# A change to a kernel

A Trainium2 kernel in raw Bass. Each change is traced through the code before it is run; then its result is given, and at the end why.

## The inputs

From the reference program:

~~~python
kernel_name = 'mk_gnn_preln_d2_gnn_r64_dba9a5'
~~~

The reference program's inputs, by name, type and shape:

~~~text
x: float32 [100000, 16]
src: int32 [50000]
dst: int32 [50000]
edge_attr_16: float32 [50000, 16]
edge_attr_8: float32 [50000, 8]
L0_gnn_W1: float32 [8, 64]
L0_gnn_b1: float32 [64]
L0_gnn_W2: float32 [64, 256]
L0_gnn_b2: float32 [256]
L0_gnn_root: float32 [16, 16]
L0_gnn_bias: float32 [16]
L0_gnn_ln_w: float32 [16]
L0_gnn_ln_b: float32 [16]
L1_gnn_W_msg: float32 [16, 256]
L1_gnn_b_msg: float32 [256]
L1_gnn_W_attn: float32 [16, 256]
L1_gnn_b_attn: float32 [256]
~~~

## The kernel

This version passes the check below. Parts that the changes do not touch are left out, as marked.

~~~python
from contextlib import ExitStack
import concourse.bass as bass
from concourse import mybir
F32 = mybir.dt.float32
I32 = mybir.dt.int32
BF16 = mybir.dt.bfloat16
ALU = mybir.AluOpType
ACT = mybir.ActivationFunctionType
X = mybir.AxisListType.X
N = 100000
E = 50000
C = 16
P = 125
T = E // P
CT = 8
CE = CT * P
NCH = T // CT
NP = N // P
NS = NP // NCH
W = C * C
HID = 64
K8 = 8
ENDS = 2 * T
EP = 100
EG = ENDS // EP
SPLITC = E // 8 // (NCH // 2)
NB = 10
NN = NP // NB
EPS = 1e-5
SKIP = float(1 << 20)
BIG = 3.0e38
LINKS1 = 52
STEPS = NCH * 4
class Chain:
    def __init__(self, sem):
        self.sem, self.count, self.loop = sem, 0, None
    def next(self):
        self.count += 1
        if self.loop is None:
            return self.count
        i, first, per = self.loop
        return i * per + (self.count - first * per)
    def enter(self, i, first, per):
        self.loop = (i, first, per)
        self.start = self.count
    def leave(self, times):
        per = self.loop[2]
        assert self.count - self.start == per, (self.count, self.start, per)
        self.count = self.start + times * per
        self.loop = None
def gnn_kernel(nc, x, src_cols, dst, dst_cols, ends, end_cols, ea16T, ea8T, W1, b1, W2, b2, root, bias, ln_w, ln_b,
               Wm, bm, Wa, ba, ident, fold, out, part=2):
    agg_tab = nc.dram_tensor("agg_tab", [N, C + 1], F32, kind="Internal").ap()
    ft_tab = nc.dram_tensor("ft_tab", [N, C], F32, kind="Internal").ap()
    x1_tab = nc.dram_tensor("x1_tab", [N, C], F32, kind="Internal").ap()
    stack_tab = nc.dram_tensor("stack_tab", [6 * C, E], BF16, kind="Internal").ap()
    flag_tab = nc.dram_tensor("flag_tab", [E], F32, kind="Internal").ap()
    row_tab = nc.dram_tensor("row_tab", [4, T, 2, W], F32, kind="Internal").ap()
    with ExitStack() as ctx:
        def sb(name, shape, dt=F32):
            return ctx.enter_context(nc.sbuf_tensor(name, shape, dt))
        def sem(name):
            return ctx.enter_context(nc.semaphore(name))
        def sem2(name):
            return [sem(f"{name}_even"), sem(f"{name}_odd")]
        hb = sb("hb", [P, NP * C])
        ident_sb = sb("ident_sb", [128, 128])
        fold_sb = sb("fold_sb", [128, C])
# ... lines 69 to 73 left out
        ones_row = sb("ones_row", [1, P])
        lnw_sb = sb("lnw_sb", [P, C])
        lnb_sb = sb("lnb_sb", [P, C])
        wf_sb = sb("wf_sb", [C + 1, 2 * W])
# ... lines 78 to 86 left out
        ARENA = 27400
        arena = sb("arena", [128, ARENA])
        place = [0]
        def carve(rows, cols, dt=F32):
            words = cols if dt != BF16 else cols // 2
            a = arena[0:rows, place[0]:place[0] + words]
            place[0] += words
            assert place[0] <= ARENA, place[0]
            return a if dt == F32 else a.bitcast(dt)
        rr = carve(P, NP * C)
        base = place[0]
        xin = [carve(P, (CT + NS) * C).rearrange("p (t c) -> p t c", c=C) for _ in range(2)]
# ... lines 99 to 111 left out
        hT = carve(128, 2 * P).rearrange("p (g e) -> p g e", g=2)
        spx = carve(128, SPLITC)
        spr = carve(128, SPLITC)
        spb = carve(128, 3 * SPLITC, BF16).rearrange("p (k n) -> p k n", k=3)
        end_seg = carve(EP, EG * (C + 1)).rearrange("p (g c) -> p g c", g=EG)
        cen = carve(128, C)
        top0 = place[0]
        place[0] = 0
        d_i = carve(P, T, I32)
        d_next = carve(P, T, I32)
        d_first = carve(P, T, I32)
        d_last = carve(P, T, I32)
        c1, c2, c3, c4 = (carve(P, T) for _ in range(4))
        dn = carve(100, 500, I32)
        dq = carve(100, 500)
        e_b = carve(128, ENDS, I32)
        e_c = carve(EP, EG, I32)
        e_n = carve(EP, EG, I32)
        e_1 = carve(EP, EG)
        e_2 = carve(EP, EG)
        assert place[0] <= base
        place[0] = top0
        zero = carve(P, NP * (C + 1) // 8)
        place[0] = base
        ag = [carve(P, NN * (C + 1)).rearrange("p (n c) -> p n c", n=NN) for _ in range(2)]
        xn = [carve(P, NN * C).rearrange("p (n c) -> p n c", n=NN) for _ in range(2)]
        nt = carve(P, NN * C).rearrange("p (n c) -> p n c", n=NN)
        nq = carve(P, NN * C).rearrange("p (n c) -> p n c", n=NN)
        nz = [carve(P, NN * C).rearrange("p (n c) -> p n c", n=NN) for _ in range(2)]
        ns = [carve(P, NN * C).rearrange("p (n c) -> p n c", n=NN) for _ in range(1)]
        nst = carve(P, 6 * NN).rearrange("p (k n) -> p k n", k=6)
        place[0] = 0
        src1 = [carve(P, CT, I32) for _ in range(2)]
        rows1 = [carve(P, CT * C).rearrange("p (t c) -> p t c", c=C) for _ in range(2)]
        h1 = [carve(P, CT * C).rearrange("p (t c) -> p t c", c=C) for _ in range(2)]
        sq1 = carve(P, CT * C).rearrange("p (t c) -> p t c", c=C)
        st1 = carve(P, 4 * CT).rearrange("p (k t) -> p k t", k=4)
        stk = [carve(6 * C + 3, CE, BF16) for _ in range(2)]
        flg = [carve(128, CE) for _ in range(2)]
        dsb = [carve(P, CE, I32) for _ in range(2)]
        dc1 = [carve(P, 2 * CT).rearrange("p (k t) -> p k t", k=2) for _ in range(2)]
        sc1 = [carve(P, CT, I32) for _ in range(2)]
        base1 = place[0]
        Sm = [carve(P, CT * P).rearrange("p (t e) -> p t e", t=CT) for _ in range(2)]
        Lm = [carve(P, CT * P).rearrange("p (t e) -> p t e", t=CT) for _ in range(2)]
        En = [carve(P, 4 * W).rearrange("p (t m w) -> p t m w", t=2, m=2) for _ in range(8)]
        Mx = [carve(128, 4 * P).rearrange("p (h e) -> p h e", h=2) for _ in range(2)]
        MT = [carve(P, 2 * W).rearrange("p (t w) -> p t w", t=2) for _ in range(2)]
        dd = [carve(P, 2 * W).rearrange("p (t w) -> p t w", t=2) for _ in range(2)]
        ex = [carve(P, 2 * W).rearrange("p (t w) -> p t w", t=2) for _ in range(2)]
        lnd = [carve(P, 2 * W).rearrange("p (t w) -> p t w", t=2) for _ in range(2)]
        Rd = [carve(P, 2 * W).rearrange("p (t w) -> p t w", t=2) for _ in range(2)]
        at = carve(P, 2 * W).rearrange("p (t w) -> p t w", t=2)
        wv = [carve(P, 2 * W).rearrange("p (t w) -> p t w", t=2) for _ in range(2)]
        arow = [carve(2, 2 * W) for _ in range(2)]
        vr = [carve(P, 2 * C).rearrange("p (t c) -> p t c", t=2) for _ in range(2)]
# ... lines 168 to 178 left out
        place[0] = base1
        fin = [carve(P, NN * C) for _ in range(3)]
        bank = [ctx.enter_context(nc.psum_tensor(f"bank{i}", [128, 512], F32)) for i in range(8)]
        s_const = sem("s_const")
# ... lines 183 to 198 left out
        s_wf = sem("s_wf")
        l0_x = sem2("l0_x")
        l0_in = sem2("l0_in")
        l0_got = sem2("l0_got")
        l0_z = sem("l0_z")
        l0_h = sem("l0_h")
        l0_w = sem("l0_w")
        l0_prod = sem("l0_prod")
        l0_hx = sem("l0_hx")
        l0_ht = sem("l0_ht")
        l0_htc = sem("l0_htc")
        l0_root = sem("l0_root")
        l0_rootc = sem("l0_rootc")
        l0_msg = sem("l0_msg")
        l0_seg = sem("l0_seg")
        l0_segc = sem("l0_segc")
        l0_sc = sem("l0_sc")
        l0_put = sem2("l0_put")
        l0_gate = sem("l0_gate")
        sp_in = sem("sp_in")
        sp_done = sem("sp_done")
        sp_out = sem("sp_out")
        l0_run = sem("l0_run")
        l0_runT = sem("l0_runT")
        l0_runc = sem("l0_runc")
        l0_end = sem("l0_end")
        n_in = sem2("n_in")
        n_sq = sem("n_sq")
        n_sqd = sem("n_sqd")
        n_z = sem("n_z")
        n_silu = sem("n_silu")
        n_x1 = sem("n_x1")
        n_out = sem("n_out")
        l1_in = sem2("l1_in")
        l1_got = sem2("l1_got")
        l1_gate = sem("l1_gate")
        l1_sp = sem("l1_sp")
        l1_ones = sem("l1_ones")
        l1_pre = sem("l1_pre")
        l1_A = sem("l1_A")
        l1_e = sem("l1_e")
        l1_T = sem("l1_T")
        l1_M = sem("l1_M")
        l1_MT = sem("l1_MT")
        l1_MTc = sem("l1_MTc")
        l1_B = sem("l1_B")
        l1_d = sem("l1_d")
        l1_ex = sem("l1_ex")
        l1_D = sem("l1_D")
        l1_ln = sem("l1_ln")
        l1_R = sem("l1_R")
        l1_w = sem("l1_w")
        l1_F = sem("l1_F")
        l1_idx = sem2("l1_idx")
        l1_sc = sem("l1_sc")
        l1_S = sem("l1_S")
        l1_L = sem("l1_L")
        l1_ac = sem("l1_ac")
        l1_rowd = sem2("l1_rowd")
        l1_rowl = sem2("l1_rowl")
        l1_rowa = sem2("l1_rowa")
        b_in = sem("b_in")
        b_row = sem("b_row")
        b_T = sem("b_T")
        b_Tc = sem("b_Tc")
        l1_Fc = sem("l1_Fc")
        l1_put = sem2("l1_put")
        b_d = sem("b_d")
        b_x = sem("b_x")
# ... lines 268 to 274 left out
        def wait_pos(eng, s, value):
            if not (isinstance(value, int) and value <= 0):
                eng.wait_ge(s, value)
        def valid(i, k):
            return not isinstance(i, int) or 0 <= 8 * i + k < STEPS
        def run_slots(eng, slot, chain=None, links=0):
            turns = STEPS // 8
            for k in range(16):
# ... lines 283 to 294 left out
        def both(a):
            return a.rearrange("p (t w) -> p t w", t=2)
        block = ctx.enter_context(nc.Block())
        def bcast_rows(ap, rows, cols):
            return ap.rearrange("(a n) -> a n", a=1).broadcast_to([rows, cols])
        x_part = x.rearrange("(p n) c -> p (n c)", p=P)
        @block.sync
        def _(sp):
            def load(i, b):
# ... lines 304 to 307 left out
                sp.dma_start(xin[b][:, CT:, :].rearrange("p t c -> p (t c)"),
                             x_part[:, bass.ds(c * NS * C, NS * C)]).then_inc(l0_x[b], 16)
                if not (isinstance(i, int) and i == 0):
                    sp.wait_ge(l0_msg, c - 1)
# ... lines 312 to 318 left out
                                 ).then_inc(sp_in, 16)
            load(0, 0)
            for dst_ap, src_ap in (
                (d_i, dst_cols), (d_first, bcast_rows(dst_cols[0, :], P, T)),
                (d_last, bcast_rows(dst_cols[P - 1, :], P, T)), (dn, dst.rearrange("(p n) -> p n", p=100)),
                (e_b, bcast_rows(ends[0:ENDS], 128, ENDS)), (e_c, end_cols[0:EP, :]),
                (e_n, end_cols[EP:2 * EP, :]),
            ):
                sp.dma_start(dst_ap, src_ap).then_inc(s_dload, 16)
            sp.wait_ge(s_pad, 1)
            sp.dma_start(d_next[0:P - 1, :], dst_cols[1:P, :]).then_inc(s_dload, 16)
            for dst_ap, src_ap in (
                (w1_sb[:, :], W1), (b1_sb[:, :], b1.rearrange("(h a) -> h a", a=1)), (w2_sb[0:HID, :], W2),
                (w2_sb[HID:HID + 1, :], b2.rearrange("(a n) -> a n", a=1)), (lnb_sb[:, :], bcast_rows(ln_b, P, C)),
                (ident_sb[:, :], ident),
            ):
                sp.dma_start(dst_ap, src_ap).then_inc(s_const, 16)
            load(0, 1)
            with sp.Fori(1, NCH // 2) as i:
                load(i, 0)
                load(i, 1)
            sp.wait_ge(l0_put[0], 128 * (NCH // 2))
            sp.wait_ge(l0_put[1], 128 * (NCH // 2))
            sp.wait_ge(l0_end, 16 * EG)
            sp.wait_ge(l0_rootc, NCH)
            sp.wait_ge(sp_out, 96 * (NCH // 2))
            for k in range(NB):
                if k >= 2:
                    sp.wait_ge(n_x1, k - 1)
                sp.dma_start(ag[k % 2].rearrange("p n c -> p (n c)"),
                             agg_tab.rearrange("(p n) c -> p (n c)", p=P)[:, k * NN * (C + 1):(k + 1) * NN * (C + 1)]
                             ).then_inc(n_in[k % 2], 16)
                sp.dma_start(xn[k % 2].rearrange("p n c -> p (n c)"), x_part[:, k * NN * C:(k + 1) * NN * C]
                             ).then_inc(n_in[k % 2], 16)
            if part == 1:
                return
            sp.wait_ge(n_x1, NB)
            sp.wait_ge(n_out, 16 * NB)
            def load1(i, k):
                c, b = 2 * i + k // 4, (k % 8) // 4
                wait_pos(sp, l1_A, 8 * (c - 1))
                sp.sem_inc(l1_sp, 1)
                wait_pos(sp, l1_M, 4 * (c - 1))
                sp.sem_inc(l1_sp, 1)
                sp.dma_start(stk[b][0:6 * C, :], stack_tab[:, bass.ds(c * CE, CE)]).then_inc(l1_in[b], 16)
                sp.dma_start(flg[b], bcast_rows(flag_tab[bass.ds(c * CE, CE)], 128, CE)).then_inc(l1_in[b], 16)
                sp.dma_start(dsb[b], bcast_rows(dst[bass.ds(c * CE, CE)], P, CE)).then_inc(l1_in[b], 16)
            def load_idx(i, k):
                c, b = 2 * i + k // 4, (k % 8) // 4
                wait_pos(sp, l1_pre, c - 1)
                sp.sem_inc(l1_sp, 1)
                sp.dma_start(src1[b], src_cols[:, bass.ds(c * CT, CT)]).then_inc(l1_idx[b], 16)
            def rows_of(m, i, k):
                return row_tab[m, bass.ds(16 * i + 2 * k, 2), :, :].rearrange("t q w -> q t w")
            def slot(i, k):
                if k % 4 == 1 and valid(i, k + 3):
                    load1(i, k + 3)
                if k % 4 == 2 and valid(i, k + 6):
                    load_idx(i, k + 6)
                if valid(i, k - 3):
# ... lines 379 to 407 left out
            sp.wait_ge(b_put, 16 * EG)
            for k in range(NB + 2):
                if k < NB:
                    if k >= 3:
                        sp.wait_ge(f_out[k % 3], 16 * (k // 3))
                    sp.dma_start(fin[k % 3], ft_tab.rearrange("(p n) c -> p (n c)", p=P)[:, k * NN * C:(k + 1) * NN * C]
                                 ).then_inc(f_in[k % 3], 16)
                if k >= 2:
                    j = k - 2
                    sp.wait_ge(f_sum, j + 1)
                    sp.dma_start(out.rearrange("(p n) c -> p (n c)", p=P)[:, j * NN * C:(j + 1) * NN * C], fin[j % 3]
                                 ).then_inc(f_out[j % 3], 16)
            for k in range(3):
                sp.wait_ge(f_out[k], 16 * len(range(k, NB, 3)))
        @block.gpsimd
        def _(pool):
            pool.memset(root_sb[:, :], 0.0).then_inc(s_root0, 1)
            pool.memset(zero, 0.0).then_inc(s_zero, 1)
            def gather(i, b):
                pool.wait_ge(l0_x[b], 32 * (i + 1))
                pool.sem_inc(l0_gate, 1)
                for t in range(CT):
                    pool.indirect_dma_start(out=xin[b][:, t, :], out_offset=None, in_=x,
                                            in_offset=bass.IndirectOffsetOnAxis(ap=src0[b][:, t:t + 1], axis=0)
                                            ).then_inc(l0_got[b], 16)
            def scatter(i, b):
                pool.wait_ge(s_zeroed, 128)
                pool.wait_ge(l0_segc, 2 * i + b + 1)
                pool.wait_ge(l0_sc, 2 * i + b + 1)
                pool.sem_inc(l0_gate, 1)
                for t in range(CT):
                    pool.indirect_dma_start(out=agg_tab, out_offset=bass.IndirectOffsetOnAxis(ap=sc0[b][:, t:t + 1], axis=0),
                                            in_=segs[b][:, t, :], in_offset=None,
                                            bounds_check=N - 1, oob_is_err=False).then_inc(l0_put[b], 16)
            gather(0, 0)
            gather(0, 1)
            with pool.Fori(1, NCH // 2) as i:
                gather(i, 0)
                scatter(i - 1, 0)
                gather(i, 1)
                scatter(i - 1, 1)
            scatter(NCH // 2 - 1, 0)
            scatter(NCH // 2 - 1, 1)
            pool.wait_ge(l0_runc, 1)
            for g in range(EG):
                pool.indirect_dma_start(out=agg_tab, out_offset=bass.IndirectOffsetOnAxis(ap=idx_e[:, g:g + 1], axis=0),
                                        in_=end_seg[:, g, :], in_offset=None,
                                        bounds_check=N - 1, oob_is_err=False).then_inc(l0_end, 16)
            for k in range(NB):
                pool.wait_ge(n_silu, k + 1)
                pool.wait_ge(n_in[k % 2], 32 * (k // 2 + 1))
                pool.tensor_tensor(hb[:, k * NN * C:(k + 1) * NN * C], ns[0].rearrange("p n c -> p (n c)"),
                                   xn[k % 2].rearrange("p n c -> p (n c)"), ALU.add).then_inc(n_x1, 1)
            if part == 1:
                return
            pool.wait_ge(s_zeroed_ft, 128)
            pool.wait_ge(n_out, 16 * NB)
            def gather1(i, d):
                b = d % 2
                pool.wait_ge(l1_idx[b], 16 * (i + d // 2 + 1))
                wait_pos(pool, l1_pre, 2 * i + d - 1)
                pool.sem_inc(l1_gate, 1)
                for t in range(CT):
                    pool.indirect_dma_start(out=rows1[b][:, t, :], out_offset=None, in_=x1_tab,
                                            in_offset=bass.IndirectOffsetOnAxis(ap=src1[b][:, t:t + 1], axis=0)
                                            ).then_inc(l1_got[b], 16)
            def scatter1(i, d):
                b = d % 2
                pool.wait_ge(l1_Fc, 2 * i + d + 1)
                pool.wait_ge(l1_sc, 2 * i + d + 1)
                pool.sem_inc(l1_gate, 1)
                for t in range(CT):
                    pool.indirect_dma_start(out=ft_tab, out_offset=bass.IndirectOffsetOnAxis(ap=sc1[b][:, t:t + 1], axis=0),
                                            in_=fts[b][:, t, :], in_offset=None,
                                            bounds_check=N - 1, oob_is_err=False).then_inc(l1_put[b], 16)
            for c in range(3):
                gather1(0, c)
            with pool.Fori(1, NCH // 2 - 1) as i:
                gather1(i, 1)
                scatter1(i, -2)
# ... lines 488 to 490 left out
            for c in range(NCH - 4, NCH):
                scatter1(0, c)
            pool.wait_ge(b_fc, 1)
            for g in range(EG):
                pool.indirect_dma_start(out=ft_tab, out_offset=bass.IndirectOffsetOnAxis(ap=idx_e[:, g:g + 1], axis=0),
                                        in_=end_ft[:, g, :], in_offset=None,
                                        bounds_check=N - 1, oob_is_err=False).then_inc(b_put, 16)
        @block.tensor
# ... lines 499 to 501 left out
            def weights(i, b, s):
                c = 2 * i + b
                if not (isinstance(i, int) and i == 0 and b == 0 and s < 2):
                    pe.wait_ge(l0_prod, 4 * c + s - 1)
                for k in range(2):
                    t = 2 * s + k
                    ins = pe.matmul(bank[s % 2][0:P, k * W:(k + 1) * W], hid[b][:, t * P:(t + 1) * P], w2_sb[:, :],
                                    start=True, stop=True)
                ins.then_inc(l0_w, 1)
            def hidden(i, d):
                b, c = d % 2, 2 * i + d
                pe.wait_ge(l0_in[b], 32 * (i + d // 2 + 1))
                wait_pos(pe, l0_h, c)
                for k in range(2):
                    ins = pe.matmul(bank[2 + k][0:HID, 0:CE // 2], w1_sb[:, :], ea8[b][:, k * CE // 2:(k + 1) * CE // 2],
                                    start=True, stop=True)
                ins.then_inc(l0_z, 1)
# ... lines 519 to 570 left out
            def edge_weights(i, k):
                b, s = (k % 8) // 4, k % 4
                n = 8 * i + k
                if s == 0:
                    if isinstance(i, int):
                        pe.wait_ge(l1_in[b], 48 * (n // 8 + 1))
                    else:
                        pe.wait_ge(l1_in[b], 48 * (i + k // 8 + 1))
                for t in range(2):
                    wait_pos(pe, l1_e, 2 * n + t - 1)
                    pe.matmul(bank[t][0:P, :], stk[b][:, (2 * s + t) * P:(2 * s + t + 1) * P], wstack[:, :],
                              start=True, stop=True).then_inc(l1_A, 1)
# ... lines 583 to 652 left out
        def _(act):
            def clear(tab, w, zeroed):
                eighth = NP * w // 8
                for k in range(8):
                    act.dma_start(tab.rearrange("(p n) c -> p (n c)", p=P)[:, k * eighth:(k + 1) * eighth],
                                  zero[:, 0:eighth]).then_inc(zeroed, 16)
# ... lines 659 to 661 left out
            act.dma_start(bias_row[0:1, :].rearrange("a (n c) -> a n c", c=C),
                          bias.rearrange("(a b n) -> a b n", a=1, b=1).broadcast_to([1, 8, C])).then_inc(s_rootl, 16)
            act.wait_ge(s_zero, 1)
            clear(agg_tab, C + 1, s_zeroed)
            for dst_ap, src_ap in (
                (lnw_sb[:, :], bcast_rows(ln_w, P, C)), (fold_sb[:, :], fold), (wf_sb[0:C, 0:W], Wm),
                (wf_sb[0:C, W:2 * W], Wa), (wf_sb[C:C + 1, 0:W], bm.rearrange("(a n) -> a n", a=1)),
                (wf_sb[C:C + 1, W:2 * W], ba.rearrange("(a n) -> a n", a=1)),
# ... lines 670 to 676 left out
            def hidden(i, d):
                b, c = d % 2, 2 * i + d
                act.wait_ge(l0_z, c + 1)
                wait_pos(act, l0_w, 4 * (c - 1))
                for k in range(2):
                    ins = nc.scalar.activation(hid[b][0:HID, k * CE // 2:(k + 1) * CE // 2],
                                               bank[2 + k][0:HID, 0:CE // 2], ACT.Silu, bias=b1_sb[:, 0:1])
                ins.then_inc(l0_h, 1)
            def chunk(i, b, last=False):
# ... lines 686 to 692 left out
                act.wait_ge(l0_root, c + 1)
                nc.scalar.activation(rr[:, bass.ds(c * NS * C, NS * C)], bank[5][0:P, 0:NS * C],
                                     ACT.Copy).then_inc(l0_rootc, 1)
                act.wait_ge(l0_seg, c + 1)
                if not (isinstance(i, int) and i == 0):
                    act.wait_ge(l0_put[b], 128 * i)
                nc.scalar.activation(bound0[:, bass.ds(c * 2 * CT, 2 * CT)], bank[7][0:C + 1, 0:2 * CT], ACT.Copy)
                nc.scalar.activation(segs[b].rearrange("p t c -> p (t c)"), bank[6][0:P, 0:CT * (C + 1)],
                                     ACT.Copy).then_inc(l0_segc, 1)
                if b == 1:
                    act.wait_ge(sp_done, i + 1)
                    for j, k in enumerate((0, 0, 1, 1, 0, 2)):
                        act.dma_start(stack_tab[j * C:(j + 1) * C, :].rearrange("c (b n) -> (c b) n", b=8)
                                      [:, bass.ds(i * SPLITC, SPLITC)], spb[:, k, :]).then_inc(sp_out, 16)
            hidden(0, 0)
            chunk(0, 0)
            chunk(0, 1)
            clear(ft_tab, C, s_zeroed_ft)
            act.wait_ge(s_wsplit, 1)
            for j, k in enumerate((0, 1, 0, 1, 2, 0)):
                act.dma_start(wstack[j * C:(j + 1) * C, :], wpart[0:C, k, :]).then_inc(s_wstack, 16)
            for k in range(3):
                act.dma_start(wstack[6 * C + k:6 * C + k + 1, :], wpart[C:C + 1, k, :]).then_inc(s_wstack, 16)
            with act.Fori(1, NCH // 2 - 1) as i:
                chunk(i, 0)
                chunk(i, 1)
            chunk(NCH // 2 - 1, 0)
            chunk(NCH // 2 - 1, 1, last=True)
            act.wait_ge(l0_runT, 1)
            nc.scalar.activation(end_seg.rearrange("p g c -> p (g c)"), bank[6][0:EP, 0:EG * (C + 1)],
                                 ACT.Copy).then_inc(l0_runc, 1)
            for k in range(NB):
                act.wait_ge(n_sq, k + 1)
                nc.scalar.activation(nq, nt, ACT.Square).then_inc(n_sqd, 1)
                act.wait_ge(n_z, k + 1)
                if k:
                    act.wait_ge(n_x1, k)
                nc.scalar.activation(ns[0], nz[k % 2], ACT.Silu).then_inc(n_silu, 1)
                if k:
                    act.dma_start(x1_tab.rearrange("(p n) c -> p (n c)", p=P)[:, (k - 1) * NN * C:k * NN * C],
                                  hb[:, (k - 1) * NN * C:k * NN * C]).then_inc(n_out, 16)
            act.wait_ge(n_x1, NB)
            act.dma_start(x1_tab.rearrange("(p n) c -> p (n c)", p=P)[:, (NB - 1) * NN * C:],
                          hb[:, (NB - 1) * NN * C:]).then_inc(n_out, 16)
            if part == 1:
                act.dma_start(out.rearrange("(p n) c -> p (n c)", p=P), hb[:, :]).then_inc(n_out, 16)
                act.wait_ge(n_out, 16 * (NB + 1))
            if part == 1:
                return
            act.preload_act_table_set("natural_log_exp_and_others")
            def slot(i, k):
                if k == 0:
                    act.preload_act_table_set("natural_log_exp_and_others")
                if valid(i, k - 4):
                    n, q = 8 * i + k - 4, k % 2
                    act.wait_ge(l1_D, n + 1)
                    wait_pos(act, l1_rowl[q], 8 * (n - k % 2))
                    wait_pos(act, l1_w, n - 1)
                    nc.scalar.activation(lnd[q], both(bank[5][0:P, :]), ACT.Ln).then_inc(l1_ln, 1)
                    act.wait_ge(l1_ln, n + 1)
                    nc.scalar.activation(Rd[q], lnd[q], ACT.Exp, scale=-1.0).then_inc(l1_R, 1)
                if valid(i, k - 2):
                    n, q = 8 * i + k - 2, k % 2
                    act.wait_ge(l1_MT, n + 1)
                    wait_pos(act, l1_B, n - 1)
                    nc.scalar.activation(MT[q], both(bank[3][0:P, :]), ACT.Copy).then_inc(l1_MTc, 1)
                if k % 4 == 1 and valid(i, k - 1):
# ... lines 760 to 796 left out
        def _(dve):
            ch = Chain(s_dve)
            V = nc.vector
            def link(ins):
                ins.then_inc(s_dve, 1)
                dve.wait_ge(s_dve, ch.next())
            def rstd(y, v, t, total):
                link(V.tensor_scalar(v, total, 1.0 / C, EPS, ALU.mult, ALU.add))
                link(V.tensor_scalar(y.bitcast(I32), v.bitcast(I32), -0.5, 1597463007.0, ALU.mult, ALU.add))
                for _ in range(3):
                    link(V.scalar_tensor_tensor(t, y, -0.5, v, ALU.mult, ALU.mult))
                    link(V.tensor_tensor(t, t, y, ALU.mult))
                    link(V.scalar_tensor_tensor(y, t, 1.5, y, ALU.add, ALU.mult))
            def wide(a, rows):
                return a.rearrange("p (n a) -> p n a", a=1).broadcast_to([P, rows, C])
            V.memset(d_next, -1).then_inc(s_pad, 1)
            for b in range(2):
# ... lines 814 to 825 left out
            link(V.scalar_tensor_tensor(c4, c1, -SKIP, c3, ALU.add, ALU.mult))
            link(V.tensor_scalar(col_i.rearrange("p c t -> p (c t)"), c4, SKIP, None, ALU.add))
            V.memset(same_e[:, 0:1], 0.0)
            V.memset(live_e[:, :], 1.0)
# ... lines 830 to 835 left out
            link(V.scalar_tensor_tensor(e_2, e_2, -SKIP, e_1, ALU.add, ALU.mult))
            link(V.tensor_scalar(idx_e[:, :], e_2, SKIP, None, ALU.add))
            V.memset(dq.rearrange("p (t e) -> p t e", e=P)[:, :, 0:1], 0.0)
            d3 = dn.rearrange("p (t e) -> p t e", e=P)
            link(V.tensor_tensor(dq.rearrange("p (t e) -> p t e", e=P)[:, :, 1:], d3[:, :, 1:], d3[:, :, :-1],
                                 ALU.is_equal))
            link(V.tensor_scalar(dq, dq, 2.0, -1.0, ALU.mult, ALU.add))
            V.tensor_scalar(dq, dq, BIG, None, ALU.mult).then_inc(s_flag, 1)
            V.memset(sc0[0], 0).then_inc(s_cols, 1)
            def centre(a, rows, groups, nth):
                m = cen[0:rows, 0:groups]
                a3 = a.rearrange("p (g o) -> p g o", o=C)
                link(V.tensor_reduce(m, a3, X, ALU.add))
                V.scalar_tensor_tensor(a3, m.rearrange("p (g a) -> p g a", a=1).broadcast_to([rows, groups, C]),
                                       -1.0 / C, a3, ALU.mult, ALU.add).then_inc(s_rootok, 1)
                dve.wait_ge(s_rootok, nth)
# ... lines 852 to 856 left out
            R = CT + NS
            def layernorm(xi):
                tot, v, y, t = (st[:, k, :] for k in range(4))
                link(V.tensor_reduce(tot, xi, X, ALU.add))
                link(V.scalar_tensor_tensor(xi, wide(tot, R), -1.0 / C, xi, ALU.mult, ALU.add))
                link(V.tensor_tensor(sq, xi, xi, ALU.mult))
                link(V.tensor_reduce(tot, sq, X, ALU.add))
                rstd(y, v, t, tot)
                return y
            def chunk(i, b):
# ... lines 867 to 870 left out
                if not (isinstance(i, int) and i == 0 and b == 0):
                    dve.wait_ge(l0_ht, c)
                V.scalar_tensor_tensor(hx, xin[b], 0.0, wide(y, R), ALU.max, ALU.mult).then_inc(l0_hx, 1)
                dve.wait_ge(l0_hx, c + 1)
                V.tensor_tensor(hb[:, bass.ds(c * NS * C, NS * C)].rearrange("p (n c) -> p n c", c=C), hx[:, CT:, :],
                                lnb_sb[:, :].rearrange("p (a c) -> p a c", a=1).broadcast_to([P, NS, C]), ALU.add)
                link(V.tensor_copy(dc0, col_f[:, bass.ds(c, 1), 0, :].rearrange("p a t -> p (a t)")))
                if not (isinstance(i, int) and i == 0):
                    dve.wait_ge(l0_seg, c - 1)
                dve.wait_ge(l0_in[b], 32 * (i + 1))
                V.tensor_tensor(S0[b], dstb[b].rearrange("p (t e) -> p t e", e=P),
                                dc0.rearrange("p (t a) -> p t a", a=1).broadcast_to([P, CT, P]), ALU.is_equal)
                for s in range(4):
                    dve.wait_ge(l0_w, 4 * c + s + 1)
                    V.tensor_tensor(prod[s % 2].rearrange("p (r o) -> p r o", o=C),
                                    bank[s % 2][0:P, :].rearrange("p (r o) -> p r o", o=C),
                                    hx[:, 2 * s:2 * s + 2, :].rearrange("p t (c a) -> p (t c) a", a=1)
                                    .broadcast_to([P, 2 * C, C]), ALU.mult).then_inc(l0_prod, 1)
                    dve.wait_ge(l0_prod, 4 * c + s + 1)
                    ins = V.tensor_reduce(msg[b][:, 2 * s:2 * s + 2, 0:C],
# ... lines 891 to 897 left out
                    if not (isinstance(i, int) and i == 0):
                        dve.wait_ge(sp_out, 96 * i)
                    link(V.tensor_copy(spb[:, 0, :], spx))
                    link(V.tensor_tensor(spr, spx, spb[:, 0, :], ALU.subtract))
                    link(V.tensor_copy(spb[:, 1, :], spr))
                    link(V.tensor_tensor(spr, spr, spb[:, 1, :], ALU.subtract))
                    V.tensor_copy(spb[:, 2, :], spr).then_inc(sp_done, 1)
            before = ch.count
            chunk(0, 0)
            chunk(0, 1)
            per = ch.count - before
            dve.wait_ge(s_wf, 16 * 6)
            link(V.tensor_copy(wpart[:, 0, :], wf_sb[:, :]))
            link(V.tensor_tensor(wres[:, :], wf_sb[:, :], wpart[:, 0, :], ALU.subtract))
            link(V.tensor_copy(wpart[:, 1, :], wres[:, :]))
            link(V.tensor_tensor(wres[:, :], wres[:, :], wpart[:, 1, :], ALU.subtract))
            V.tensor_copy(wpart[:, 2, :], wres[:, :]).then_inc(s_wsplit, 1)
            with dve.Fori(1, NCH // 2) as i:
                ch.enter(i, 1, per)
                chunk(i, 0)
                chunk(i, 1)
            ch.leave(NCH // 2 - 1)
            dve.wait_ge(l0_segc, NCH)
            link(V.tensor_tensor(bound0[:, :], bound0[:, :], live_e[0:C + 1, :], ALU.mult))
            V.tensor_tensor_scan(bound0[:, :], same_e[0:C + 1, :], bound0[:, :], 0.0, ALU.mult, ALU.add
                                 ).then_inc(l0_run, 1)
            for k in range(NB):
                a, z = ag[k % 2], nz[k % 2]
                tot, v, y, t, cnt, rc = (nst[:, j, :] for j in range(6))
                dve.wait_ge(n_in[k % 2], 32 * (k // 2 + 1))
                link(V.tensor_scalar(cnt, a[:, :, C:C + 1].rearrange("p n a -> p (n a)"), 1.0, None, ALU.max))
                link(V.reciprocal(rc, cnt))
                link(V.tensor_tensor(nt, a[:, :, 0:C], wide(rc, NN), ALU.mult))
                link(V.tensor_tensor(nt, nt, rr[:, k * NN * C:(k + 1) * NN * C].rearrange("p (n c) -> p n c", c=C),
                                     ALU.add))
                link(V.tensor_reduce(tot, nt, X, ALU.add))
                link(V.tensor_scalar(tot, tot, -1.0 / C, None, ALU.mult))
                V.tensor_tensor(nt, nt, wide(tot, NN), ALU.add).then_inc(n_sq, 1)
                dve.wait_ge(n_sqd, k + 1)
                link(V.tensor_reduce(tot, nq, X, ALU.add))
                rstd(y, v, t, tot)
                link(V.tensor_tensor(nt, nt, wide(y, NN), ALU.mult))
                link(V.tensor_tensor(nt, nt, lnw_sb[:, :].rearrange("p (a c) -> p a c", a=1)
                                     .broadcast_to([P, NN, C]), ALU.mult))
                if k >= 2:
                    dve.wait_ge(n_silu, k - 1)
                V.tensor_tensor(z, nt, hb[:, k * NN * C:(k + 1) * NN * C].rearrange("p (n c) -> p n c", c=C),
                                ALU.add).then_inc(n_z, 1)
                dve.wait_ge(n_z, k + 1)
            if part == 1:
                return
            dve.wait_ge(n_x1, NB)
            for b in range(2):
                ins = V.memset(stk[b][6 * C:6 * C + 3, :], 1.0)
            ins.then_inc(l1_ones, 1)
            def prelude(i, b):
                c = 2 * i + b
                xi = rows1[b]
                dve.wait_ge(l1_got[b], 128 * (i + 1))
                tot, v, y, t = (st1[:, j, :] for j in range(4))
                link(V.tensor_reduce(tot, xi, X, ALU.add))
                link(V.tensor_scalar(tot, tot, -1.0 / C, None, ALU.mult))
                link(V.tensor_tensor(xi, xi, wide(tot, CT), ALU.add))
                link(V.tensor_tensor(sq1, xi, xi, ALU.mult))
                link(V.tensor_reduce(tot, sq1, X, ALU.add))
                rstd(y, v, t, tot)
                link(V.tensor_tensor(sq1, xi, wide(y, CT), ALU.mult))
                wait_pos(dve, l1_L, c - 1)
                V.tensor_scalar(h1[b], sq1, 0.0, None, ALU.max).then_inc(l1_pre, 1)
                link(V.tensor_copy(dc1[b], col_f[:, bass.ds(c, 1), :, :].rearrange("p a k t -> p (a k) t")))
            def same_segment(i, b):
                c = 2 * i + b
                wait_pos(dve, l1_F, 4 * (c - 1))
                V.tensor_tensor(Sm[b], dsb[b].rearrange("p (t e) -> p t e", e=P),
                                dc1[b][:, 0, :].rearrange("p (t a) -> p t a", a=1).broadcast_to([P, CT, P]),
                                ALU.is_equal).then_inc(l1_S, 1)
            def slot(i, k):
                if valid(i, k) and k % 4 == 0:
                    prelude(i, k // 4)
                if valid(i, k):
                    n, b, s = 8 * i + k, k // 4, k % 4
                    wait_pos(dve, l1_rowd[k % 2], 16 * (n - 6 - k % 2))
                    for t in range(2):
                        dve.wait_ge(l1_A, 2 * n + t + 1)
                        V.tensor_tensor(En[k % 8][:, t, :, :].rearrange("p m (i o) -> p m i o", o=C),
                                        bank[t][0:P, :].rearrange("p (m i o) -> p m i o", m=2, o=C),
                                        h1[b][:, 2 * s + t, :].rearrange("p (m i o) -> p m i o", m=1, o=1)
                                        .broadcast_to([P, 2, C, C]), ALU.mult).then_inc(l1_e, 1)
                if valid(i, k) and k % 4 == 1:
                    same_segment(i, k // 4)
# ... lines 988 to 1019 left out
            link(V.tensor_scalar(bm_sf, same_e[:, :], 2.0, -1.0, ALU.mult, ALU.add))
            V.tensor_scalar(bm_nf, bm_nf, BIG, None, ALU.mult)
            V.memset(bm_c[:, :, 0:1], 0.0)
            link(V.tensor_scalar(bm_sf, bm_sf, BIG, None, ALU.mult))
            for h in range(2):
                link(V.tensor_tensor(bm_m[:, h, :], bound1[:, 0, h, :], bm_nf, ALU.min))
                link(V.tensor_tensor_scan(bm_x[:, h, :], bm_sf, bm_m[:, h, :], 0.0, ALU.min, ALU.max))
                link(V.tensor_tensor(bm_c[:, h, 1:], bm_x[:, h, :-1], bm_x[:, h, 1:], ALU.subtract))
                link(V.tensor_scalar(bm_c[:, h, :], bm_c[:, h, :], 0.0, None, ALU.min))
                ins = V.tensor_tensor(bm_w[:, h, :], bm_m[:, h, :], bm_x[:, h, :], ALU.subtract)
            ins.then_inc(b_d, 1)
# ... lines 1031 to 1039 left out
            ins.then_inc(b_q, 1)
            for k in range(NB):
                dve.wait_ge(f_in[k % 3], 16 * (k // 3 + 1))
                V.tensor_tensor(fin[k % 3], fin[k % 3], hb[:, k * NN * C:(k + 1) * NN * C], ALU.add).then_inc(f_sum, 1)
_OUTS = [((N, C), 'float32')]
PART = 2
def kernel(**inputs):
# ... lines 1047 to 1054 left out
    sent = {
# ... lines 1056 to 1063 left out
        "fold": _np.tile(_np.eye(C, dtype=_np.float32), (8, 1)),
    }
    arrays, args = {}, []
    for name, value in sent.items():
        value = _np.ascontiguousarray(value)
        arrays[f"in_{name}_dram"] = value
        args.append(nc.dram_tensor(f"in_{name}_dram", value.shape, _mybir.dt.from_np(value.dtype),
                                   kind="ExternalInput").ap())
    for i, (shape, dtype) in enumerate(_OUTS):
        args.append(nc.dram_tensor(f"out_{i}_dram", shape, _mybir.dt.from_np(_np.dtype(dtype)),
# ... lines 1074 to 1078 left out
~~~

## The check

Each version is built for the chip and then run in the instruction-level simulator with its race detector on. The run must end, and the outputs must be finite and agree with the reference within bounds. A version can fail by a data race, a semaphore race, a deadlock, NaN or inf, wrong values, a read of memory that it has not written, or a refusal by the build. The simulator fills memory that was never written with NaN and refuses most reads of bytes that still belong to an earlier tile.

## Change 1, to the kernel above

~~~diff
--- before.py
+++ after.py
@@ -135,10 +135,9 @@
         place[0] = base
         ag = [carve(P, NN * (C + 1)).rearrange("p (n c) -> p n c", n=NN) for _ in range(2)]
         xn = [carve(P, NN * C).rearrange("p (n c) -> p n c", n=NN) for _ in range(2)]
-        nt = carve(P, NN * C).rearrange("p (n c) -> p n c", n=NN)
+        nt = [carve(P, NN * C).rearrange("p (n c) -> p n c", n=NN) for _ in range(3)]
         nq = carve(P, NN * C).rearrange("p (n c) -> p n c", n=NN)
-        nz = [carve(P, NN * C).rearrange("p (n c) -> p n c", n=NN) for _ in range(2)]
-        ns = [carve(P, NN * C).rearrange("p (n c) -> p n c", n=NN) for _ in range(1)]
+        ns = [carve(P, NN * C) for _ in range(2)]
         nst = carve(P, 6 * NN).rearrange("p (k n) -> p k n", k=6)
         place[0] = 0
         src1 = [carve(P, CT, I32) for _ in range(2)]
@@ -223,8 +222,11 @@
         l0_runc = sem("l0_runc")
         l0_end = sem("l0_end")
         n_in = sem2("n_in")
+        n_xin = sem2("n_xin")
+        n_row = sem("n_row")
         n_sq = sem("n_sq")
-        n_sqd = sem("n_sqd")
+        n_y = sem("n_y")
+        n_w = sem("n_w")
         n_z = sem("n_z")
         n_silu = sem("n_silu")
         n_x1 = sem("n_x1")
@@ -342,14 +344,19 @@
             sp.wait_ge(l0_end, 16 * EG)
             sp.wait_ge(l0_rootc, NCH)
             sp.wait_ge(sp_out, 96 * (NCH // 2))
-            for k in range(NB):
-                if k >= 2:
-                    sp.wait_ge(n_x1, k - 1)
-                sp.dma_start(ag[k % 2].rearrange("p n c -> p (n c)"),
-                             agg_tab.rearrange("(p n) c -> p (n c)", p=P)[:, k * NN * (C + 1):(k + 1) * NN * (C + 1)]
-                             ).then_inc(n_in[k % 2], 16)
-                sp.dma_start(xn[k % 2].rearrange("p n c -> p (n c)"), x_part[:, k * NN * C:(k + 1) * NN * C]
-                             ).then_inc(n_in[k % 2], 16)
+            for k in range(NB + 1):
+                if k < NB:
+                    if k >= 2:
+                        sp.wait_ge(n_row, k - 1)
+                    sp.dma_start(ag[k % 2].rearrange("p n c -> p (n c)"),
+                                 agg_tab.rearrange("(p n) c -> p (n c)", p=P)
+                                 [:, k * NN * (C + 1):(k + 1) * NN * (C + 1)]).then_inc(n_in[k % 2], 16)
+                if k:
+                    j = k - 1
+                    if j >= 2:
+                        sp.wait_ge(n_x1, j - 1)
+                    sp.dma_start(xn[j % 2].rearrange("p n c -> p (n c)"), x_part[:, j * NN * C:(j + 1) * NN * C]
+                                 ).then_inc(n_xin[j % 2], 16)
             if part == 1:
                 return
             sp.wait_ge(n_x1, NB)
@@ -453,11 +460,24 @@
                 pool.indirect_dma_start(out=agg_tab, out_offset=bass.IndirectOffsetOnAxis(ap=idx_e[:, g:g + 1], axis=0),
                                         in_=end_seg[:, g, :], in_offset=None,
                                         bounds_check=N - 1, oob_is_err=False).then_inc(l0_end, 16)
+            def weigh(k):
+                r = nt[k % 3]
+                pool.wait_ge(n_y, k + 1)
+                pool.tensor_tensor(r, r, lnw_sb[:, :].rearrange("p (a c) -> p a c", a=1).broadcast_to([P, NN, C]),
+                                   ALU.mult).then_inc(n_w, 1)
+                pool.wait_ge(n_w, k + 1)
+                pool.tensor_tensor(r, r, hb[:, k * NN * C:(k + 1) * NN * C].rearrange("p (n c) -> p n c", c=C),
+                                   ALU.add).then_inc(n_z, 1)
+            def residual(k):
+                pool.wait_ge(n_silu, k + 1)
+                pool.wait_ge(n_xin[k % 2], 16 * (k // 2 + 1))
+                pool.tensor_tensor(hb[:, k * NN * C:(k + 1) * NN * C], ns[k % 2],
+                                   xn[k % 2].rearrange("p n c -> p (n c)"), ALU.add).then_inc(n_x1, 1)
             for k in range(NB):
-                pool.wait_ge(n_silu, k + 1)
-                pool.wait_ge(n_in[k % 2], 32 * (k // 2 + 1))
-                pool.tensor_tensor(hb[:, k * NN * C:(k + 1) * NN * C], ns[0].rearrange("p n c -> p (n c)"),
-                                   xn[k % 2].rearrange("p n c -> p (n c)"), ALU.add).then_inc(n_x1, 1)
+                weigh(k)
+                if k:
+                    residual(k - 1)
+            residual(NB - 1)
             if part == 1:
                 return
             pool.wait_ge(s_zeroed_ft, 128)
@@ -721,16 +741,22 @@
             act.wait_ge(l0_runT, 1)
             nc.scalar.activation(end_seg.rearrange("p g c -> p (g c)"), bank[6][0:EP, 0:EG * (C + 1)],
                                  ACT.Copy).then_inc(l0_runc, 1)
-            for k in range(NB):
-                act.wait_ge(n_sq, k + 1)
-                nc.scalar.activation(nq, nt, ACT.Square).then_inc(n_sqd, 1)
-                act.wait_ge(n_z, k + 1)
+            for k in range(NB + 1):
+                if k < NB:
+                    act.wait_ge(n_row, k + 1)
+                    if k:
+                        act.wait_ge(n_y, k)
+                    nc.scalar.activation(nq, nt[k % 3], ACT.Square).then_inc(n_sq, 1)
                 if k:
-                    act.wait_ge(n_x1, k)
-                nc.scalar.activation(ns[0], nz[k % 2], ACT.Silu).then_inc(n_silu, 1)
-                if k:
-                    act.dma_start(x1_tab.rearrange("(p n) c -> p (n c)", p=P)[:, (k - 1) * NN * C:k * NN * C],
-                                  hb[:, (k - 1) * NN * C:k * NN * C]).then_inc(n_out, 16)
+                    act.wait_ge(n_z, k)
+                    if k >= 3:
+                        act.wait_ge(n_x1, k - 2)
+                    nc.scalar.activation(ns[(k - 1) % 2], nt[(k - 1) % 3].rearrange("p n c -> p (n c)"),
+                                         ACT.Silu).then_inc(n_silu, 1)
+                if k >= 2:
+                    act.wait_ge(n_x1, k - 1)
+                    act.dma_start(x1_tab.rearrange("(p n) c -> p (n c)", p=P)[:, (k - 2) * NN * C:(k - 1) * NN * C],
+                                  hb[:, (k - 2) * NN * C:(k - 1) * NN * C]).then_inc(n_out, 16)
             act.wait_ge(n_x1, NB)
             act.dma_start(x1_tab.rearrange("(p n) c -> p (n c)", p=P)[:, (NB - 1) * NN * C:],
                           hb[:, (NB - 1) * NN * C:]).then_inc(n_out, 16)
@@ -921,29 +947,28 @@
             link(V.tensor_tensor(bound0[:, :], bound0[:, :], live_e[0:C + 1, :], ALU.mult))
             V.tensor_tensor_scan(bound0[:, :], same_e[0:C + 1, :], bound0[:, :], 0.0, ALU.mult, ALU.add
                                  ).then_inc(l0_run, 1)
-            for k in range(NB):
-                a, z = ag[k % 2], nz[k % 2]
-                tot, v, y, t, cnt, rc = (nst[:, j, :] for j in range(6))
-                dve.wait_ge(n_in[k % 2], 32 * (k // 2 + 1))
+            cnt, rc, tot, v, y, t = (nst[:, j, :] for j in range(6))
+            def mean_and_root(k):
+                a, r = ag[k % 2], nt[k % 3]
+                dve.wait_ge(n_in[k % 2], 16 * (k // 2 + 1))
                 link(V.tensor_scalar(cnt, a[:, :, C:C + 1].rearrange("p n a -> p (n a)"), 1.0, None, ALU.max))
                 link(V.reciprocal(rc, cnt))
-                link(V.tensor_tensor(nt, a[:, :, 0:C], wide(rc, NN), ALU.mult))
-                link(V.tensor_tensor(nt, nt, rr[:, k * NN * C:(k + 1) * NN * C].rearrange("p (n c) -> p n c", c=C),
-                                     ALU.add))
-                link(V.tensor_reduce(tot, nt, X, ALU.add))
-                link(V.tensor_scalar(tot, tot, -1.0 / C, None, ALU.mult))
-                V.tensor_tensor(nt, nt, wide(tot, NN), ALU.add).then_inc(n_sq, 1)
-                dve.wait_ge(n_sqd, k + 1)
+                if k >= 3:
+                    dve.wait_ge(n_silu, k - 2)
+                link(V.tensor_tensor(r, a[:, :, 0:C], wide(rc, NN), ALU.mult))
+                V.tensor_tensor(r, r, rr[:, k * NN * C:(k + 1) * NN * C].rearrange("p (n c) -> p n c", c=C),
+                                ALU.add).then_inc(n_row, 1)
+            def normalise(k):
+                dve.wait_ge(n_sq, k + 1)
                 link(V.tensor_reduce(tot, nq, X, ALU.add))
                 rstd(y, v, t, tot)
-                link(V.tensor_tensor(nt, nt, wide(y, NN), ALU.mult))
-                link(V.tensor_tensor(nt, nt, lnw_sb[:, :].rearrange("p (a c) -> p a c", a=1)
-                                     .broadcast_to([P, NN, C]), ALU.mult))
-                if k >= 2:
-                    dve.wait_ge(n_silu, k - 1)
-                V.tensor_tensor(z, nt, hb[:, k * NN * C:(k + 1) * NN * C].rearrange("p (n c) -> p n c", c=C),
-                                ALU.add).then_inc(n_z, 1)
-                dve.wait_ge(n_z, k + 1)
+                V.tensor_tensor(nt[k % 3], nt[k % 3], wide(y, NN), ALU.mult).then_inc(n_y, 1)
+                dve.wait_ge(n_y, k + 1)
+            mean_and_root(0)
+            for k in range(NB):
+                if k + 1 < NB:
+                    mean_and_root(k + 1)
+                normalise(k)
             if part == 1:
                 return
             dve.wait_ge(n_x1, NB)
~~~

### Trace

1. The diff, hunk by hunk.
 - Arena: `nt` goes from one buffer to three, `nz` (two) goes, and `ns` becomes two flat buffers.
 - Semaphores: `n_sqd` goes; `n_xin`, `n_row`, `n_y`, `n_w` come.
 - SP: `ag` loads wait on `n_row`; `xn` loads trail by one trip and count on `n_xin`.
 - Pool: `weigh` and `residual` replace one add.
 - Act: the Square/Silu loop is skewed, with NB + 1 trips.
 - DVE: `mean_and_root` and `normalise` replace the loop; the reduce and subtraction of the row mean go.

2. Semaphore values, SP against DVE. `ag[k % 2]` is refilled for k = 2 after `n_row >= 1`, and `n_row` comes from the second op of `mean_and_root(0)`, whose linked predecessors read `a`. `n_in[k % 2]` gains 16 per trip, and the wait `16 * (k // 2 + 1)` gives 16, 16, 32, ..., 80 for k = 9. Trip k + 2 cannot be in flight before trip k has been read, so no increments mix. `n_xin` has the same shape, guarded by `n_x1 >= j - 1`. Counts agree.

3. Could slot reuse of `nt` go wrong? `mean_and_root(3)` writes `nt[0]` after `n_silu >= 1`, which is Silu(0), the last reader of `nt[0]`. `mean_and_root(9)` waits for 7, which is Silu(6). Between these, Square(k) waits `n_row >= k + 1`, `normalise(k)` waits `n_sq >= k + 1`, `weigh(k)` waits `n_y >= k + 1`, its second op waits `n_w`, and Silu waits `n_z`. The chain is closed.

4. `nq` and `ns`. Square(k) overwrites `nq` after `n_y >= k`, which follows the reduce of trip k - 1. Silu(j) writes `ns[j % 2]`; at k = 3, j = 2, the wait `n_x1 >= 1` covers residual(0), which read `ns[0]`. For j = 9, k = 10, the wait is 8, which covers residual(7). Both hold.

5. Could the skew deadlock? SP trip 3 waits `n_x1 >= 1`: residual(0) sits behind weigh(1), which needs normalise(1), which follows mean_and_root(2), whose `ag` was issued in SP trip 2. SP trip 4 waits `n_x1 >= 2`, needing normalise(2) behind mean_and_root(3); `ag` 3 was issued in trip 3, and its wait `n_silu >= 1` needs Act trip 1, which needs `n_row` 2 and `n_y` 1. The final trip is `xn` 9 after `n_x1 >= 8`. No cycle appears.

6. Does dropping the mean subtraction change the values? The kernel has `centre(a, rows, groups, nth)`, which removes the mean over 16 outputs, and `cen` is `[128, C]`, wide enough for the 16 groups of `w2_sb`. If W2 with b2, root and bias are centred, the aggregate and `rr` are both mean-free, and dividing by `cnt` keeps that. The calls are in left-out lines 852 to 856, so this is plausible but not shown. It stays a small risk of wrong values.

7. Operands. `pool.tensor_tensor` takes SBUF only, `ns[k % 2]` and `hb` are both `[P, 1280]`, and Silu gets two flat operands. Legal. Pool now reads `lnw_sb` and `hb`; `n_y` comes from DVE, which wrote `hb` itself and uses the constants earlier. The constant wait, DVE's `dve.wait_ge(s_wf, 16 * 6)`, is printed; the line that increments `s_wf` is not.

8. Arena total, in words. NN = 80 and NN * C = 1280; base = 12800 after `rr`. `ag` 2720 ends at 15520, `xn` 2560 at 18080, `nt` 3840 at 21920, `nq` at 23200, `ns` 2560 at 25760, `nst` 480 at 26240. This is under 27400, so the assert holds. The old end was 24960. The phase is therefore 1280 words longer; what lies in 24960..26240 from before?

9. `zero` is carved at `top0` with 800 * 17 / 8 = 1700 words. Its assert demands top0 + 1700 <= 27400, so top0 <= 25700. The new end 26240 exceeds any such top0, so the node phase overlaps `zero` wherever top0 lies above base. An estimate of top0 from printed uses: xin 768; hid, ea8, dstb and S0 about 2000 each; prod 1024; hx and sq 384 each; st 96; msg and segs 272 each; small index buffers 40; hT 250; spx, spr and spb 875; end_seg 136; cen 16. That is about 12517, so top0 is about 25317. The old phase ended below it; the new `nst` (25760..26240) and the tail of `ns[1]` (24480..25760) fall inside `zero`.

10. Is `zero` dead by then? `clear(agg_tab, ...)` is covered by `s_zeroed` in every scatter. `clear(ft_tab, C, s_zeroed_ft)` makes eight Act-queue DMAs that read `zero[:, 0:1600]`, roughly 25317..26917. The only printed wait on `s_zeroed_ft` is Pool's `pool.wait_ge(s_zeroed_ft, 128)`, after the node loop.

11. The first write there is DVE's `cnt` in `mean_and_root(0)` (plane 0 of `nst`). DVE waits on `n_in[0]`, whose SP DMA follows waits on `l0_put`, `l0_end`, `l0_rootc` and `sp_out`. None of these counts the ft clear. The `sp_out` DMAs come later on the same Act queue, but the Trainium skill's DMA page states that completion is not FIFO per issuing engine, so they do not prove the clear's reads done. Act's own later instructions do not wait for it either. Act's `chunk` is partly left out (lines 686 to 692), so an unseen wait is not excluded.

12. The neighbouring buffers `end_seg` and `cen` are safe: SP waits `l0_end >= 16 * EG` before the first `ag` load, and the Act write of `end_seg` precedes that. `spb` is covered by `sp_out`.

13. Weighing. The handshakes of the new pipeline close. What remains is the longer arena: DVE writes to `nst` and Act writes to `ns[1]` against the reads of `zero` by the ft clear, unordered by any printed wait. The clear would be finished in time, so values would likely survive, but the two accesses have no order for a race detector. Lost centring ranks second. The forecast is a data race on `zero`, with a residual chance that an unseen wait or queue order covers it.

Verdict before the run: it fails with a data race (chance of passing: 35 in 100).

### Result

The version passed the check.

## Why change 1 passed

A near version deadlocked:

~~~text
DeadlockException: Deadlock detected!
simulate(): machine quiescent with 19 timeline(s) still parked — deadlock:
  core 0 I-1112: parked on SemWait { wait: SyncWait { sync_type: semaphore, id: 151, ant_name: Some("n_y"), wait_mode: sem_ge_imm, wait_value: Some(2), wait_reg: None }, receive_overhead_ns: 35 }
  core 0 I-148: parked on SemWait { wait: SyncWait { sync_type: semaphore, id: 155, ant_name: Some("n_x1"), wait_mode: sem_ge_imm, wait_value: Some(1), wait_reg: None }, receive_overhead_ns: 0 }
[cut]
~~~

From that version to this one (the hunks that bear on the fault; 3 others are left out):

~~~diff
--- before.py
+++ after.py
@@ -344,13 +345,17 @@
             sp.wait_ge(l0_rootc, NCH)
             sp.wait_ge(sp_out, 96 * (NCH // 2))
-            for k in range(NB):
-                if k >= 2:
-                    sp.wait_ge(n_row, k - 1)
-                    sp.wait_ge(n_x1, k - 1)
-                sp.dma_start(ag[k % 2].rearrange("p n c -> p (n c)"),
-                             agg_tab.rearrange("(p n) c -> p (n c)", p=P)[:, k * NN * (C + 1):(k + 1) * NN * (C + 1)]
-                             ).then_inc(n_in[k % 2], 16)
-                sp.dma_start(xn[k % 2].rearrange("p n c -> p (n c)"), x_part[:, k * NN * C:(k + 1) * NN * C]
-                             ).then_inc(n_in[k % 2], 16)
+            for k in range(NB + 1):
+                if k < NB:
+                    if k >= 2:
+                        sp.wait_ge(n_row, k - 1)
+                    sp.dma_start(ag[k % 2].rearrange("p n c -> p (n c)"),
+                                 agg_tab.rearrange("(p n) c -> p (n c)", p=P)
+                                 [:, k * NN * (C + 1):(k + 1) * NN * (C + 1)]).then_inc(n_in[k % 2], 16)
+                if k:
+                    j = k - 1
+                    if j >= 2:
+                        sp.wait_ge(n_x1, j - 1)
+                    sp.dma_start(xn[j % 2].rearrange("p n c -> p (n c)"), x_part[:, j * NN * C:(j + 1) * NN * C]
+                                 ).then_inc(n_xin[j % 2], 16)
             if part == 1:
                 return
~~~

It could most easily have broken in SP's shared load loop. DVE runs `mean_and_root(k + 1)` before `normalise(k)`, and Pool runs `weigh(k)` before `residual(k - 1)`. So `n_x1` reaches 1 only after `weigh(1)`, which needs `n_y >= 2`. That needs `normalise(1)`, hence `mean_and_root(2)`, hence `ag` load 2.

The near version held that load behind `sp.wait_ge(n_x1, k - 1)`, which is 1 at k = 2, and closed the ring. The message fits: I-1112, parked on `n_y` for 2, is likely Pool in `weigh(1)`. I-148, parked on `n_x1` for 1, is likely SP, since Act would still be waiting for `n_row >= 3`.

Here the only wait directly in front of `ag` k is `sp.wait_ge(n_row, k - 1)`. The wait `sp.wait_ge(n_x1, j - 1)` stands in front of `xn` and first acts in trip 3, after `ag` 3 is issued. SP runs in order, so it also holds back `ag` 4 and later; but in trip k it asks for `n_x1 >= k - 2`, which needs only `ag` k - 1, already issued. `n_xin` keeps DVE's `n_in` count free of `xn`. The deciding rule comes from the code: an in-order engine's wait must not depend on a load queued behind it.

The longer arena is ordered too, by `sp.wait_ge(sp_out, 96 * (NCH // 2))`. That part rests on the skill page on DMA; how the detector ordered it is not shown.

On a chip. No chip run of this version is shown, and a pass in the simulator leaves that open.

The trace in hindsight. Step 11 went wrong: "so they do not prove the clear's reads done". It took the warning that completion is not FIFO per issuing engine and assumed it covers this case. The same Trainium skill page says the semaphore increment lands only after every earlier write from that SDMA engine.

By its rule for k, the clear's 125 partitions use the lowest-numbered 5 engines. Each later `sp_out` store has 128 rows on both sides, so it uses all 16. The wait for 96 * 25 = 2400 is the full count of 25 * 6 * 16, so on those five engines the clear's writes have landed, and its reads of `zero` with them, before SP's first `ag` load and so before DVE's first `cnt` write. The overlap in step 9, of which only the exact place is an estimate, is therefore harmless.

Step 5 did close the deadlock correctly. The second fault it feared, lost centring in step 6, is absent: values passed, consistent with `centre`. Step 13 repeats the fault of step 11 in "unordered by any printed wait". In step 2, `n_row` comes from the fourth op of `mean_and_root(0)`, not the second; the conclusion there holds, and the other counts from printed lines stand.

To carry over. When a load loop feeds a skewed pipeline, follow each buffer-free wait back through the in-order engines to see whether it depends on a load queued behind it. Before calling an earlier DMA unordered, compare the engine sets: a full count on a later DMA of the same queue covers it where the later one uses every engine of the earlier.
